# A change to a kernel

A Trainium2 kernel in raw Bass. Each change is traced through the code before it is run; then its result is given, and at the end why.

## The inputs

From the reference program:

~~~python
kernel_name = 'mk_flamingo_gated_d1_seqx_r8_f94d82'
~~~

The reference program's inputs, by name, type and shape:

~~~text
x: float32 [64, 128, 128]
ctx_1024: float32 [64, 77, 128]
g_xattn: float32 [1]
g_ffn: float32 [1]
L0_xattn_Wk: float32 [128, 128]
L0_xattn_Wq: float32 [128, 128]
L0_xattn_Wv: float32 [128, 128]
L0_ffn_sim_matrix: float32 [128, 16]
L0_ffn_gates: float32 [16]
L0_ffn_q_proj: float32 [16, 128, 128]
L0_ffn_k_proj: float32 [16, 128, 128]
L0_ffn_v_proj: float32 [16, 128, 128]
L0_ffn_o_proj: float32 [16, 128, 128]
~~~

## The kernel

This version passes the check below. Parts that the changes do not touch are left out, as marked.

~~~python
from contextlib import ExitStack
import concourse.bass as bass
from concourse import mybir
ALU = mybir.AluOpType
ACT = mybir.ActivationFunctionType
F32 = mybir.dt.float32
F16 = mybir.dt.float16
U32 = mybir.dt.uint32
I32 = mybir.dt.int32
AX_X = mybir.AxisListType.X
ABSMAX = bass.bass_isa.ReduceOp.absmax
P = 128
G = 4
Q, K, V, O = range(4)
EPS = 1e-5
X_UP = 4096.0
W_UP = 16384.0
Z_SLOTS = 4
SUM_SLOTS = 8
SUM_STEPS = 6
GATE_STEPS = 13
EXP_AT = 8
Z_LATE = {0: (10, 11), 1: (12, 13), 2: (14, 15)}
Z_EARLY = {8: (0,), 9: (1,), 10: (2, 3), 11: (4,), 12: (5, 6), 13: (7,), 14: (8,), 15: (9,)}
EARLY = 10
def flamingo_gated_moe_attention(nc, x, ctx_in, g_xattn, g_ffn, Wk, Wq, Wv, sim_matrix, gates,
                                 q_proj, k_proj, v_proj, o_proj, out):
    B, T, C = x.shape
    _, S, _ = ctx_in.shape
    E = sim_matrix.shape[1]
    assert T == P and C == P and E == 16 and B % G == 0
    NG = B // G
    N = G * P
    LOOP = (3, NG - 3)
    CHUNK = B // 4
    RSQRT_C = float(P) ** -0.5
    with ExitStack() as ctx:
        def sb(name, shape, dt=F32):
            return ctx.enter_context(nc.sbuf_tensor(name, shape, dt))
        def psum(name):
            return ctx.enter_context(nc.psum_tensor(name, [P, N], F32))
        def sem(name):
            return ctx.enter_context(nc.semaphore(name))
        x_all = sb("x_all", [P, B, C])
        ctx_g = sb("ctx_g", [S, G, C])
        w_hi = sb("w_hi", [P, 4, E, P], F16)
        w_lo = sb("w_lo", [P, 4, E, P], F16)
# ... lines 48 to 123 left out
        o_hi = sb("o_hi", [P, N], F16)
        o_lo = sb("o_lo", [P, N], F16)
        w_out = sb("w_out", [P, G, E])
        parts = sb("parts", [P, SUM_SLOTS, 4, P])
        acc_p = [psum("acc_q"), psum("acc_k"), psum("acc_v")]
        wb_p = psum("wb")
        y_p = [psum("y0"), psum("y1")]
# ... lines 131 to 136 left out
        out_stored = sem("out_stored")
# ... lines 138 to 198 left out
        oT_ps = sem("oT_ps")
        o_hi_done = sem("o_hi_done")
        o_lo_done = sem("o_lo_done")
        rsum_c_done = sem("rsum_c_done")
        rs_c_done = sem("rs_c_done")
        w_out_done = sem("w_out_done")
        y_ps = sem("y_ps")
        y_scaled = sem("y_scaled")
        sum_step = sem("sum_step")
        block = ctx.enter_context(nc.Block())
        def wait(eng, s, count):
            if not isinstance(count, int) or count > 0:
                eng.wait_ge(s, count)
        def plain(eng):
            eng.sem_inc(passed, 1)
        def cap(groups):
            return min(groups, NG) if isinstance(groups, int) else groups
        def has(g):
            return not isinstance(g, int) or 0 <= g < NG
        def passes(eng, body, loads=()):
            for i in range(-2, LOOP[0]):
                body(i)
            for load in loads:
                eng.wait_ge(load, 16)
            with eng.Fori(LOOP[0], LOOP[1]) as i:
                body(i)
            for i in range(LOOP[1], NG + 2):
                body(i)
        def z_work(i, s):
            late = [(i, e) for e in Z_LATE.get(s, ())] if has(i) else []
            return late + ([(i + 1, e) for e in Z_EARLY.get(s, ())] if has(i + 1) else [])
        def wait_low(eng, g, e):
            if e < EARLY:
                wait(eng, lo_pool, EARLY * g + e + 1)
            else:
                wait(eng, lo_dve, (E - EARLY) * g + e - EARLY + 1)
        def rows(t, g, b):
            return t[:, bass.ds(G * g + b, 1), :].rearrange("p a c -> p (a c)")
        def tok(b):
            return slice(b * P, (b + 1) * P)
        @block.sync
        def _(sp):
            x_v = x.rearrange("b n c -> n b c")
            c_v = ctx_in.rearrange("b s c -> s b c")
            sp.dma_start(x_all[:, 0:CHUNK, :], x_v[:, 0:CHUNK, :]).then_inc(x_in[0], 16)
            for dst, src in ((wq_sb, Wq), (wk_sb, Wk), (wv_sb, Wv), (sim_sb, sim_matrix)):
                sp.dma_start(dst[:], src).then_inc(small_in, 16)
            sp.dma_start(gx[:], g_xattn.partition_broadcast(P)).then_inc(small_in, 16)
            sp.dma_start(gf[:], g_ffn.partition_broadcast(P)).then_inc(small_in, 16)
            sp.dma_start(gates_b[:], gates.partition_broadcast(P)).then_inc(small_in, 16)
            sp.dma_start(ctx_g[:], c_v[:, 0:G, :]).then_inc(ctx_loaded, 16)
            for m, w in enumerate((q_proj, k_proj, v_proj, o_proj)):
                sp.dma_start(stage[:, m], w.rearrange("e c h -> c e h")).then_inc(proj_in[m], 16)
            for c in range(1, 4):
                sp.dma_start(x_all[:, c * CHUNK:(c + 1) * CHUNK, :],
                             x_v[:, c * CHUNK:(c + 1) * CHUNK, :]).then_inc(x_in[c], 16)
            o_v = out.rearrange("b n c -> n b c")
            def load_context(g):
                sp.wait_ge(ctxT_ps, g)
                sp.dma_start(ctx_g[:], c_v[:, bass.ds(G * g, G), :]).then_inc(ctx_loaded, 16)
            def store(g):
                sp.wait_ge(sum_step, G * SUM_STEPS * g + G * SUM_STEPS)
                sp.dma_start(o_v[:, bass.ds(G * g, G), :], x_all[:, bass.ds(G * g, G), :]).then_inc(out_stored, 16)
            for g in range(1, 5):
                load_context(g)
            with sp.Fori(5, NG) as g:
                load_context(g)
                store(g - 5)
            for g in range(NG - 5, NG):
                store(g)
            sp.wait_ge(out_stored, 16 * NG)
        @block.gpsimd
        def _(pool):
            nc.gpsimd.memset(ident[:], 0.0).then_inc(pool_set, 1)
            nc.gpsimd.memset(ident16[:], 0.0).then_inc(pool_set, 1)
            nc.gpsimd.memset(sel[:], 0.0).then_inc(pool_set, 1)
            nc.gpsimd.memset(ones[:], 1.0)
            nc.gpsimd.memset(minus_half[:], -0.5)
            nc.gpsimd.memset(plus_half[:], 0.5)
            nc.gpsimd.iota(iota_i[:], pattern=[[1, E]], base=0, channel_multiplier=0).then_inc(pool_set, 1)
            pool.wait_ge(pool_set, 4)
            for m in (ident, ident16):
                nc.gpsimd.affine_select(out=m[:], in_=m[:], compare_op=ALU.not_equal, fill=1.0, base=0,
                                        pattern=[[-1, P]], channel_multiplier=1)
            nc.gpsimd.affine_select(out=sel[:], in_=sel[:], compare_op=ALU.not_equal, fill=1.0, base=0,
                                    pattern=[[-1, E], [0, P]], channel_multiplier=1).then_inc(pool_set, 1)
            pool.wait_ge(pool_set, 5)
            nc.gpsimd.affine_select(out=sel[:], in_=sel[:], compare_op=ALU.not_equal, fill=1.0, base=-E,
                                    pattern=[[-1, E], [0, P]], channel_multiplier=1).then_inc(consts, 1)
            def setup_norms():
                pool.wait_ge(prep_dve, 3)
                nc.gpsimd.tensor_tensor(sim_nrm[:], sim_sq[:], plus_half[:], ALU.pow).then_inc(nrm_root, 1)
            def setup_max():
                pool.wait_ge(wmax_done, 4)
                nc.gpsimd.partition_all_reduce(wmax_all[:], wmax[:], P, ABSMAX).then_inc(wmax_shared, 1)
            def first_rstd(g):
                wait(pool, bn1_done, 2 * g + 2)
                plain(pool)
                nc.gpsimd.tensor_scalar(rstd1[:], mv1[:, :, 1], EPS, None, ALU.add).then_inc(rstd1_done, 1)
                wait(pool, rstd1_done, 2 * g + 1)
                nc.gpsimd.tensor_tensor(rstd1[:], rstd1[:], minus_half[:], ALU.pow).then_inc(rstd1_done, 1)
            def second_rstd(g):
                wait(pool, bn2_done, 2 * g + 2)
                plain(pool)
                nc.gpsimd.tensor_scalar(rstd2[:], mv2[:, :, 1], EPS, None, ALU.add)
                wait(pool, rnorm_done, g)
                plain(pool)
                nc.gpsimd.tensor_scalar(norm2[:], mv2[:, :, 1], float(C), None, ALU.mult).then_inc(rstd2_done, 1)
                wait(pool, rstd2_done, 2 * g + 1)
                nc.gpsimd.tensor_tensor(rstd2[:], rstd2[:], minus_half[:], ALU.pow).then_inc(rstd2_done, 1)
                nc.gpsimd.tensor_tensor(norm2[:], norm2[:], plus_half[:, 0:G], ALU.pow).then_inc(norm_step, 1)
                wait(pool, norm_step, 2 * g + 1)
                nc.gpsimd.tensor_tensor(norm2[:], norm2[:], rstd2[:], ALU.mult).then_inc(norm_step, 1)
            def body(i):
                g1, g2, gc, gd = i + 2, i + 1, i - 1, i - 2
                if isinstance(i, int) and i == -2:
                    first_rstd(0)
                def z_low(g, e):
                    wait(pool, z_hi_done, E * g + e + 1)
                    nc.gpsimd.tensor_tensor(z[:, 1, e, :], z_full[:, e % Z_SLOTS, :], z[:, 0, e, :],
                                            ALU.subtract).then_inc(lo_pool, 1)
                def sum_pairs(g, k):
                    b, q = divmod(k, E // 4)
                    slot = k % SUM_SLOTS
                    if k in (4, 8, 12):
                        sum_rest(g, b - 1)
                    if q % 2 == 1:
                        wait(pool, y_scaled, 4 * G * g + k + 1)
                        nc.gpsimd.tensor_tensor(parts[:, slot - 1], parts[:, slot - 1], parts[:, slot],
                                                ALU.add).then_inc(sum_step, 1)
                    if k == 4 * G - 1:
                        sum_rest(g, G - 1)
                def sum_rest(g, b):
                    first = 4 * b % SUM_SLOTS
                    n = SUM_STEPS * (G * g + b)
                    wait(pool, sum_step, n + 2)
                    nc.gpsimd.tensor_tensor(parts[:, first], parts[:, first], parts[:, first + 2],
                                            ALU.add).then_inc(sum_step, 1)
                    wait(pool, sum_step, n + 3)
                    nc.gpsimd.tensor_tensor(parts[:, first, 0:2], parts[:, first, 0:2], parts[:, first, 2:4],
                                            ALU.add).then_inc(sum_step, 1)
                    wait(pool, sum_step, n + 4)
                    nc.gpsimd.tensor_tensor(parts[:, first, 0], parts[:, first, 0], parts[:, first, 1],
                                            ALU.add).then_inc(sum_step, 1)
                    wait(pool, sum_step, n + 5)
                    plain(pool)
                    nc.gpsimd.tensor_tensor(rows(x_all, g, b), rows(x_all, g, b), parts[:, first, 0],
                                            ALU.add).then_inc(sum_step, 1)
                for s in range(E):
                    for g, e in z_work(i, s):
                        if e < EARLY:
                            z_low(g, e)
                    if s < 8 and has(gd):
                        sum_pairs(gd, 8 + s)
                    if s >= 9 and has(gc):
                        sum_pairs(gc, s - 9)
                    if s == 8 and has(gc):
                        wait(pool, rsum_c_done, gc + 1)
                        if isinstance(i, int):
                            pool.wait_ge(prep_dve, 6)
                        plain(pool)
                        nc.gpsimd.tensor_scalar(rs_c[:], rsum_c[:], out_scale[:], None,
                                                ALU.mult).then_inc(rs_c_done, 1)
                        wait(pool, rs_c_done, gc + 1)
                        wait(pool, y_scaled, 4 * G * gc)
                        plain(pool)
                        nc.gpsimd.tensor_tensor(w_out[:], w_all[:, bass.ds(G * gc, G), :],
                                                rs_c[:].unsqueeze(2).broadcast_to([P, G, E]),
                                                ALU.mult).then_inc(w_out_done, 1)
                    if s == 11 and has(g1 + 1):
                        first_rstd(g1 + 1)
                    if s == 4 and isinstance(i, int) and i == -2:
                        setup_norms()
                    if s == 13 and isinstance(i, int) and i == -2:
                        setup_max()
                if has(g1):
                    second_rstd(g1)
                if has(gc):
                    sum_pairs(gc, 7)
            passes(pool, body)
        @block.scalar
        def _(act):
            act.wait_ge(small_in, 16 * 7)
            nc.scalar.activation(tanh_x[:], gx[:], ACT.Tanh)
            nc.scalar.activation(tanh_f[:], gf[:], ACT.Tanh)
            nc.scalar.activation(sig[:], gates_b[:], ACT.Sigmoid).then_inc(tanh_done, 1)
            act.wait_ge(tanh_done, 1)
            act.wait_ge(prep_pe, 2)
            nc.scalar.activation(m_qk[:], acc_p[Q][:, 0:P], ACT.Copy)
            nc.scalar.activation(wvT[:], acc_p[K][:, 0:P], ACT.Copy, scale=tanh_x[:]).then_inc(tanh_done, 1)
            def weight_high(m):
                act.wait_ge(prep_dve, 5)
                nc.scalar.activation(w_hi[:, m], stage[:, m], ACT.Copy, scale=w_up[:, m:m + 1]).then_inc(hi_done, 1)
            def z_high(g, e):
                wait(act, z_full_done, E * g + e + 1)
                wait(act, expert_used, E * (g - 1) + e + 1)
                nc.scalar.activation(z[:, 0, e, :], z_full[:, e % Z_SLOTS, :], ACT.Copy).then_inc(z_hi_done, 1)
            def body(i):
                g1, g2, gc = i + 2, i + 1, i - 1
                for s in range(E):
                    if s == E - 1 and has(i):
                        wait(act, cscore_ps, i)
                        wait(act, v_ps, i)
                        for m, dst in enumerate((qT, kT, vT)):
                            wait(act, acc_ps[m], i + 1)
                            nc.scalar.activation(dst[:], acc_p[m][:], ACT.Copy,
                                                 scale=1.0 / (X_UP * W_UP)).then_inc(acc_sb[m], 1)
                    if s == 2 and has(gc):
                        wait(act, cmax_done, 2 * gc + 2)
                        wait(act, cpT_ps, gc)
# ... lines 409 to 416 left out
                    if s == 0 and has(gc):
                        wait(act, v_ps, gc + 1)
                        wait(act, oT_ps, gc)
                        nc.scalar.activation(v_sb[:].rearrange("p b h -> p (b h)"), m0[:],
                                             ACT.Copy).then_inc(v_tok_sb, 1)
                    if s == 2 and has(g2):
                        wait(act, x2T_ps, g2 + 1)
                        wait(act, z_full_done, E * g2)
                        nc.scalar.activation(x2T[:], m0[:], ACT.Copy, scale=X_UP).then_inc(x2T_sb, 1)
                    if s in (3, 6, 8, 10) and isinstance(i, int) and i == -1:
                        weight_high((3, 6, 8, 10).index(s))
                    if s == 3 and has(g1):
                        wait(act, xnT_ps, g1 + 1)
                        wait(act, qxT_ps, g1)
                        nc.scalar.activation(xnT[:], m1[:], ACT.Copy).then_inc(xnT_sb, 1)
                    if s == 5 and has(g2):
                        wait(act, gate_arg_done, g2 + 1)
                        nc.scalar.activation(gate_e[:], gate_arg[:], ACT.Exp).then_inc(gate_exp, 1)
                    if s == 5 and has(gc):
                        wait(act, cpT_ps, gc + 1)
                        wait(act, oT_ps, gc)
                        nc.scalar.activation(pcT[:], m1[:], ACT.Copy).then_inc(cpT_sb, 1)
                    if s == 6 and has(g1):
                        wait(act, qxT_ps, g1 + 1)
                        wait(act, xscore_ps, g1)
                        nc.scalar.activation(qxT[:], m0[:], ACT.Copy, scale=RSQRT_C).then_inc(qxT_sb, 1)
                        wait(act, ctxT_ps, g1 + 1)
                        wait(act, vx_ps, g1)
                        nc.scalar.activation(ctxT[:], m1[:, 0:G * S], ACT.Copy).then_inc(ctxT_sb, 1)
                    if s == 7 and has(g2):
                        wait(act, wT_ps, g2 + 1)
                        wait(act, wb_ps, E * g2)
                        nc.scalar.activation(w_splitT[:], m1[0:2 * E, 0:N // 2].bitcast(F16),
                                             ACT.Copy).then_inc(wT_sb, 1)
                    if s == 8 and has(gc):
                        wait(act, oT_ps, gc + 1)
                        wait(act, y_ps, 4 * G * gc)
                        nc.scalar.activation(o_hi[:], m0[:], ACT.Copy).then_inc(o_hi_done, 1)
                    if s == 9 and has(g1):
                        wait(act, xmax_done, g1 + 1)
# ... lines 457 to 461 left out
                                                        accum_out=sum_x[:, b:b + 1])
                        last.then_inc(xexp_done, 1)
                    if s == 10 and has(g1):
                        wait(act, vx_ps, g1 + 1)
                        wait(act, att_ps, g1)
                        nc.scalar.activation(vx[:], m0[0:S, :], ACT.Copy).then_inc(vx_sb, 1)
                    if s == 12 and has(g1):
                        wait(act, pxT_ps, g1 + 1)
                        nc.scalar.activation(pxT[:], m1[0:S, :], ACT.Copy).then_inc(pxT_sb, 1)
            passes(act, body)
        @block.vector
        def _(dve):
            def stats(g, src, bn, mv, done):
                plain(dve)
                for b in range(G):
                    last = nc.vector.bn_stats(bn[:, b, :], rows(src, g, b))
                last.then_inc(done, 1)
                wait(dve, done, 2 * g + 1)
                plain(dve)
                for b in range(G):
                    last = nc.vector.bn_aggr(mv[:, b, :], bn[:, b, :])
                last.then_inc(done, 1)
            def setup():
                dve.wait_ge(small_in, 16 * 7)
                nc.vector.tensor_tensor(sim_sq[:], sim_sb[:], sim_sb[:], ALU.mult).then_inc(prep_dve, 1)
                dve.wait_ge(consts, 1)
                nc.vector.tensor_copy(iota_f[:], iota_i[:]).then_inc(prep_dve, 1)
                dve.wait_ge(prep_pe, 3)
                nc.vector.tensor_copy(sim_sq[:], acc_p[V][:, 0:E]).then_inc(prep_dve, 1)
            def weight_max(m):
                dve.wait_ge(proj_in[m], 16)
                nc.vector.tensor_reduce(wmax[:, m:m + 1], stage[:, m].rearrange("p e h -> p (e h)"), AX_X,
                                        ALU.max, apply_absolute_value=True).then_inc(wmax_done, 1)
            def setup_weights():
                dve.wait_ge(nrm_root, 1)
                step = prep_chain
                nc.vector.tensor_scalar(sim_nrm[:], sim_nrm[:], 1e-12, None, ALU.max).then_inc(step, 1)
                dve.wait_ge(step, 1)
                nc.vector.reciprocal(sim_nrm[:], sim_nrm[:]).then_inc(step, 1)
                dve.wait_ge(step, 2)
                nc.vector.tensor_tensor(sn[:], sim_sb[:], sim_nrm[:], ALU.mult).then_inc(prep_dve, 1)
                dve.wait_ge(wmax_shared, 1)
                nc.vector.tensor_scalar(wmax_all[:], wmax_all[:], 2.0 ** -60, 2.0 ** 60, ALU.max,
                                        ALU.min).then_inc(step, 1)
                dve.wait_ge(step, 3)
                nc.vector.tensor_scalar(w_pow[:].bitcast(U32), wmax_all[:].bitcast(U32), 0x7F800000, None,
                                        ALU.bitwise_and).then_inc(step, 1)
                dve.wait_ge(step, 4)
                nc.vector.reciprocal(w_up[:], w_pow[:]).then_inc(step, 1)
                nc.vector.tensor_scalar(score_scale[:], w_pow[:, Q:Q + 1], w_pow[:, K:K + 1], RSQRT_C,
                                        ALU.mult, ALU.mult)
                nc.vector.tensor_scalar(out_scale[:], w_pow[:, V:V + 1], w_pow[:, O:O + 1], 1.0 / W_UP,
                                        ALU.mult, ALU.mult).then_inc(step, 1)
                dve.wait_ge(step, 6)
                nc.vector.tensor_scalar(w_up[:], w_up[:], W_UP, None, ALU.mult).then_inc(prep_dve, 1)
                dve.wait_ge(tanh_done, 1)
                nc.vector.tensor_scalar(out_scale[:], out_scale[:], tanh_f[:], None, ALU.mult).then_inc(prep_dve, 1)
            def weight_low(m):
                dve.wait_ge(hi_done, m + 1)
                nc.vector.scalar_tensor_tensor(
                    out=w_lo[:, m].rearrange("p e h -> p (e h)"), in0=stage[:, m].rearrange("p e h -> p (e h)"),
                    scalar=w_up[:, m:m + 1], in1=w_hi[:, m].rearrange("p e h -> p (e h)"),
                    op0=ALU.mult, op1=ALU.subtract).then_inc(lo_done, 1)
            def gate_logits(g):
                def link(ins, n):
                    ins.then_inc(gate_step, 1)
                    dve.wait_ge(gate_step, GATE_STEPS * g + n)
# ... lines 529 to 539 left out
                def link(ins, n):
                    ins.then_inc(gate_step, 1)
                    dve.wait_ge(gate_step, GATE_STEPS * g + n)
# ... lines 543 to 561 left out
                def link(ins, n):
                    ins.then_inc(gate_step, 1)
                    dve.wait_ge(gate_step, GATE_STEPS * g + n)
# ... lines 565 to 576 left out
            def z_scale(g, e):
                n = E * g + e
                wait(dve, wb_ps, n + 1)
                if e >= Z_SLOTS:
                    wait_low(dve, g, e - Z_SLOTS)
                else:
                    wait_low(dve, g - 1, E + e - Z_SLOTS)
                nc.vector.tensor_tensor(z_full[:, e % Z_SLOTS, :], wb_p[:], x2T[:],
                                        ALU.mult).then_inc(z_full_done, 1)
            def z_low(g, e):
                wait(dve, z_hi_done, E * g + e + 1)
                nc.vector.tensor_tensor(z[:, 1, e, :], z_full[:, e % Z_SLOTS, :], z[:, 0, e, :],
                                        ALU.subtract).then_inc(lo_dve, 1)
            def scale_outputs(g, k):
                b, q = divmod(k, E // 4)
                slot = k % SUM_SLOTS
                wait(dve, y_ps, 4 * G * g + k + 1)
                if k == 0:
                    wait(dve, w_out_done, g + 1)
                if q == 0:
                    wait(dve, sum_step, SUM_STEPS * (G * g + b - 1))
                nc.vector.tensor_tensor(parts[:, slot], y_p[k % 2][:].rearrange("p (e c) -> p e c", e=4),
                                        w_out[:, b, 4 * q:4 * q + 4].unsqueeze(2).broadcast_to([P, 4, P]),
                                        ALU.mult).then_inc(y_scaled, 1)
            def normed(g, dst, mv, rstd, done):
                for b in range(G):
                    last = nc.vector.tensor_scalar(dst[:, b, :], rows(x_all, g, b), mv[:, b, 0:1],
                                                   rstd[:, b:b + 1], ALU.subtract, ALU.mult)
                last.then_inc(done, 1)
            def first_stats(g):
                if isinstance(g, int):
                    dve.wait_ge(x_in[g * G // CHUNK], 16)
                wait(dve, rstd1_done, 2 * g)
                stats(g, x_all, bn1, mv1, bn1_done)
            def body(i):
                g1, g2, gc, gd = i + 2, i + 1, i - 1, i - 2
                first, second = isinstance(i, int) and i == -2, isinstance(i, int) and i == -1
                if first:
                    first_stats(0)
                    setup()
                for s in range(E):
                    zs = z_work(i, s)
                    for g, e in zs[:-1]:
                        z_scale(g, e)
                    if s < 8 and has(gd):
                        scale_outputs(gd, 8 + s)
                    if s >= 9 and has(gc):
                        scale_outputs(gc, s - 9)
                    if s == 2 and has(g1):
                        wait(dve, rstd1_done, 2 * g1 + 2)
                        wait(dve, xnT_ps, g1)
                        normed(g1, xn, mv1, rstd1, xn_done)
                    for g, e in zs[-1:]:
                        z_scale(g, e)
                    if s == 0 and has(g2):
                        wait(dve, rstd2_done, 2 * g2 + 2)
                        wait(dve, x2T_ps, g2)
                        normed(g2, x2, mv2, rstd2, x2_done)
                    if s == 1 and has(gc):
# ... lines 636 to 640 left out
                        nc.vector.tensor_scalar(nmax_c[:], nmax_c[:], score_scale[:], None,
                                                ALU.mult).then_inc(cmax_done, 1)
                    if s == 3 and has(g2):
                        wait(dve, norm_step, 2 * g2 + 2)
                        nc.vector.tensor_scalar(rnorm2[:], norm2[:], 1e-12, X_UP, ALU.max,
                                                ALU.mult).then_inc(rnorm_done, 1)
                        wait(dve, rnorm_done, g2 + 1)
                        nc.vector.reciprocal(rnorm2[:], rnorm2[:]).then_inc(rnorm_inv, 1)
# ... lines 649 to 659 left out
                    if s == 8 and has(gc):
                        wait(dve, o_hi_done, gc + 1)
                        nc.vector.tensor_tensor(o_lo[:], m0[:], o_hi[:], ALU.subtract).then_inc(o_lo_done, 1)
                    if s == 9 and has(g1):
                        wait(dve, xscore_ps, g1 + 1)
# ... lines 665 to 680 left out
                    if s == 15 and has(g1):
                        wait(dve, x1_done, g1 + 1)
                        wait(dve, norm_step, 2 * g1)
                        stats(g1, x_all, bn2, mv2, bn2_done)
                    for g, e in zs:
                        if e >= EARLY:
                            z_low(g, e)
                    if s in (2, 3, 10, 12) and first:
                        weight_max((2, 3, 10, 12).index(s))
                    if s == 15 and first:
                        setup_weights()
                    if s in (8, 10, 12, 14) and second:
                        weight_low((8, 10, 12, 14).index(s))
                if has(gc):
                    scale_outputs(gc, 7)
            passes(dve, body, x_in)
        @block.tensor
        def _(pe):
            pe.wait_ge(small_in, 16 * 7)
            pe.wait_ge(consts, 1)
            nc.tensor.matmul(acc_p[Q][:, 0:P], wq_sb[:], wk_sb[:], start=True, stop=True).then_inc(prep_pe, 1)
            nc.tensor.transpose(acc_p[K][:, 0:P], wv_sb[:], ident[:]).then_inc(prep_pe, 1)
            pe.wait_ge(prep_dve, 1)
            nc.tensor.matmul(acc_p[V][:, 0:E], ones[:], sim_sq[:], start=True, stop=True).then_inc(prep_pe, 1)
            def broadcast_weights(g, e):
                n = E * g + e
                if e == 0:
                    wait(pe, wT_sb, g + 1)
                wait(pe, z_full_done, n)
                nc.tensor.matmul(wb_p[:], sel[:, e, :], w_splitT[:], start=True, stop=True).then_inc(wb_ps, 1)
            def out_chunk(g, k):
                b, q = divmod(k, E // 4)
                if k == 0:
                    wait(pe, o_lo_done, g + 1)
                    if isinstance(g, int) and g == 0:
                        pe.wait_ge(lo_done, 4)
                wait(pe, y_scaled, 4 * G * g + k - 1)
                for n, (lhs, rhs) in enumerate(((o_hi, w_hi), (o_hi, w_lo), (o_lo, w_hi))):
                    last = nc.tensor.matmul(y_p[k % 2][:], lhs[:, tok(b)],
                                            rhs[:, O, 4 * q:4 * q + 4, :].rearrange("p e h -> p (e h)"),
                                            start=(n == 0), stop=(n == 2))
                last.then_inc(y_ps, 1)
            def body(i):
                g1, g2, gc, gd = i + 2, i + 1, i - 1, i - 2
                for s in range(E):
                    zs = z_work(i, s)
                    if has(i):
                        if isinstance(i, int) and i == 0 and s == 0:
                            pe.wait_ge(lo_done, 3)
                        wait_low(pe, i, s)
                        for m in (Q, K, V):
                            if s == 0:
                                wait(pe, acc_sb[m], i)
                            for n, (w, half) in enumerate(((w_hi, 0), (w_lo, 0), (w_hi, 1))):
                                last = nc.tensor.matmul(acc_p[m][:], w[:, m, s, :], z[:, half, s, :],
                                                        start=(s == 0 and n == 0), stop=(s == E - 1 and n == 2))
                            if s == E - 1:
# ... lines 738 to 740 left out
                                    broadcast_weights(g, e)
                        if s < E - 1:
                            last.then_inc(expert_used, 1)
                        else:
                            pe.sem_inc(expert_used, 1)
                    else:
                        for g, e in zs[:-1]:
                            broadcast_weights(g, e)
                    if s < 8 and has(gd):
                        out_chunk(gd, 8 + s)
                    if s >= 9 and has(gc):
                        out_chunk(gc, s - 9)
                    for g, e in zs[-1:]:
                        broadcast_weights(g, e)
                    if s == 0 and has(gc):
                        wait(pe, acc_sb[V], gc + 1)
                        wait(pe, x1_done, cap(i + 2))
                        if isinstance(i, int):
                            wait(pe, o_lo_done, gc)
                        for b in range(G):
                            last = nc.tensor.transpose(m0[:, tok(b)], vT[:, tok(b)], ident[:])
                        last.then_inc(v_ps, 1)
                    if s == 1 and has(gc):
# ... lines 764 to 795 left out
                    if s == 6 and has(g1):
# ... lines 797 to 799 left out
                        if not (isinstance(i, int) and i == -2):
                            wait(pe, gate_step, GATE_STEPS * (i + 1) + 1)
                        nc.tensor.matmul(m0[:], m_qk[:], xnT[:], start=True, stop=True).then_inc(qxT_ps, 1)
                        wait(pe, ctx_loaded, 16 * g1 + 16)
                        wait(pe, cpT_sb, cap(i))
# ... lines 805 to 835 left out
                    if s == 10 and has(g1):
                        wait(pe, o_lo_done, cap(i))
                        for b in range(G):
                            last = nc.tensor.matmul(m0[0:S, tok(b)], ctxT[:, b * S:(b + 1) * S], wvT[:],
                                                    start=True, stop=True)
                        last.then_inc(vx_ps, 1)
                    if s == 12 and has(g1):
                        wait(pe, xexp_done, g1 + 1)
                        for b in range(G):
                            last = nc.tensor.transpose(m1[0:S, tok(b)], px[:, b, :], ident[:])
                        last.then_inc(pxT_ps, 1)
                    if s == 14 and has(g1):
                        wait(pe, pxT_sb, g1 + 1)
                        wait(pe, vx_sb, g1 + 1)
                        for b in range(G):
                            last = nc.tensor.matmul(m0[:, tok(b)], pxT[:, tok(b)], vx[:, tok(b)],
                                                    start=True, stop=True)
                        last.then_inc(att_ps, 1)
                if has(gc):
                    out_chunk(gc, 7)
            passes(pe, body)
_INS = ['x', 'ctx_1024', 'g_xattn', 'g_ffn', 'L0_xattn_Wk', 'L0_xattn_Wq', 'L0_xattn_Wv', 'L0_ffn_sim_matrix',
        'L0_ffn_gates', 'L0_ffn_q_proj', 'L0_ffn_k_proj', 'L0_ffn_v_proj', 'L0_ffn_o_proj']
def kernel(**inputs):
    import numpy as _np
    import concourse.bacc as _bacc
    from concourse import mybir as _mybir
    from concourse.bass_utils import run_bass_kernel_spmd as _run
    nc = _bacc.Bacc("TRN2", target_bir_lowering=False, num_devices=1)
    arrays, args = {}, []
    for name in _INS:
        a = _np.ascontiguousarray(inputs[name])
        arrays[f"in_{name}_dram"] = a
        args.append(nc.dram_tensor(f"in_{name}_dram", a.shape, _mybir.dt.from_np(a.dtype), kind="ExternalInput").ap())
    out = nc.dram_tensor("out_dram", arrays["in_x_dram"].shape, _mybir.dt.float32, kind="ExternalOutput").ap()
# ... lines 871 to 874 left out
~~~

## The check

Each version is built for the chip and then run in the instruction-level simulator with its race detector on. The run must end, and the outputs must be finite and agree with the reference within bounds. A version can fail by a data race, a semaphore race, a deadlock, NaN or inf, wrong values, a read of memory that it has not written, or a refusal by the build. The simulator fills memory that was never written with NaN and refuses most reads of bytes that still belong to an earlier tile. The race detector takes semaphore waits and drains, with what follows from them, as order. Queue order serves between TensorE's matmuls and transposes, except in the row-tile case below; on another engine it does not order a compute instruction's write after an earlier compute instruction's read, whatever the distance. It also counts as data races, when nothing orders them, two engines on one PSUM bank and 32-partition quadrant, reads included; two matmuls from different row tiles of one tiling mode into one bank and quadrant; and two Pool instructions in which different Q7 cores both read or both write the same 16 partitions, the cores being counted from each operand's start partition. A wait on an engine's compute instruction covers its earlier compute instructions. Most reads of SBUF or PSUM bytes last written under another tensor's name are refused, padding included.

## Change 1, to the kernel above

~~~diff
--- before.py
+++ after.py
@@ -205,6 +205,8 @@
         y_ps = sem("y_ps")
         y_scaled = sem("y_scaled")
         sum_step = sem("sum_step")
+        end_scaled = sem("end_scaled")
+        end_step = sem("end_step")
         block = ctx.enter_context(nc.Block())
         def wait(eng, s, count):
             if not isinstance(count, int) or count > 0:
@@ -227,6 +229,9 @@
         def z_work(i, s):
             late = [(i, e) for e in Z_LATE.get(s, ())] if has(i) else []
             return late + ([(i + 1, e) for e in Z_EARLY.get(s, ())] if has(i + 1) else [])
+        END = [(NG - 2, 2), (NG - 1, 0), (NG - 1, 2)]
+        END_SCALED = 4 * G * (NG - 2) + 2 * 4
+        END_SUMMED = G * (NG - 2) + 2
         def wait_low(eng, g, e):
             if e < EARLY:
                 wait(eng, lo_pool, EARLY * g + e + 1)
@@ -264,9 +269,15 @@
             with sp.Fori(5, NG) as g:
                 load_context(g)
                 store(g - 5)
-            for g in range(NG - 5, NG):
+            for g in range(NG - 5, NG - 2):
                 store(g)
-            sp.wait_ge(out_stored, 16 * NG)
+            for p, (g, b) in enumerate(END):
+                sp.wait_ge(sum_step, SUM_STEPS * (END_SUMMED + p + 1))
+                sp.wait_ge(end_step, SUM_STEPS * (p + 1))
+                first = G * g if p == 0 else G * g + b
+                sp.dma_start(o_v[:, first:G * g + b + 2, :],
+                             x_all[:, first:G * g + b + 2, :]).then_inc(out_stored, 16)
+            sp.wait_ge(out_stored, 16 * (NG + 1))
         @block.gpsimd
         def _(pool):
             nc.gpsimd.memset(ident[:], 0.0).then_inc(pool_set, 1)
@@ -321,16 +332,14 @@
                     b, q = divmod(k, E // 4)
                     slot = k % SUM_SLOTS
                     if k in (4, 8, 12):
-                        sum_rest(g, b - 1)
+                        sum_rest(g, b - 1, 4 * (b - 1) % SUM_SLOTS, SUM_STEPS * (G * g + b - 1))
                     if q % 2 == 1:
                         wait(pool, y_scaled, 4 * G * g + k + 1)
                         nc.gpsimd.tensor_tensor(parts[:, slot - 1], parts[:, slot - 1], parts[:, slot],
                                                 ALU.add).then_inc(sum_step, 1)
-                    if k == 4 * G - 1:
-                        sum_rest(g, G - 1)
-                def sum_rest(g, b):
-                    first = 4 * b % SUM_SLOTS
-                    n = SUM_STEPS * (G * g + b)
+                    if k == 4 * G - 1 or (k == 7 and isinstance(i, int) and i == NG - 1):
+                        sum_rest(g, b, 4 * b % SUM_SLOTS, SUM_STEPS * (G * g + b))
+                def sum_rest(g, b, first, n):
                     wait(pool, sum_step, n + 2)
                     nc.gpsimd.tensor_tensor(parts[:, first], parts[:, first], parts[:, first + 2],
                                             ALU.add).then_inc(sum_step, 1)
@@ -344,14 +353,30 @@
                     plain(pool)
                     nc.gpsimd.tensor_tensor(rows(x_all, g, b), rows(x_all, g, b), parts[:, first, 0],
                                             ALU.add).then_inc(sum_step, 1)
+                end = isinstance(i, int) and i >= NG
+                def end_sum(pair, n):
+                    g, b = END[pair]
+                    done = SUM_STEPS * (END_SUMMED + pair)
+                    if n in (2, 6):
+                        pool.wait_ge(y_scaled, END_SCALED + 4 * pair + n // 2 + 1)
+                        nc.gpsimd.tensor_tensor(parts[:, n // 2 - 1], parts[:, n // 2 - 1], parts[:, n // 2],
+                                                ALU.add).then_inc(sum_step, 1)
+                    if n == 7:
+                        sum_rest(g, b, 0, done)
                 for s in range(E):
                     for g, e in z_work(i, s):
                         if e < EARLY:
                             z_low(g, e)
                     if s < 8 and has(gd):
-                        sum_pairs(gd, 8 + s)
+                        if end:
+                            end_sum(END.index((gd, 2)), s)
+                        else:
+                            sum_pairs(gd, 8 + s)
                     if s >= 9 and has(gc):
-                        sum_pairs(gc, s - 9)
+                        if end:
+                            end_sum(END.index((gc, 0)), s - 9)
+                        else:
+                            sum_pairs(gc, s - 9)
                     if s == 8 and has(gc):
                         wait(pool, rsum_c_done, gc + 1)
                         if isinstance(i, int):
@@ -360,7 +385,11 @@
                         nc.gpsimd.tensor_scalar(rs_c[:], rsum_c[:], out_scale[:], None,
                                                 ALU.mult).then_inc(rs_c_done, 1)
                         wait(pool, rs_c_done, gc + 1)
-                        wait(pool, y_scaled, 4 * G * gc)
+                        if end:
+                            pool.wait_ge(y_scaled, END_SCALED + 4)
+                            pool.wait_ge(end_scaled, 4)
+                        else:
+                            wait(pool, y_scaled, 4 * G * gc)
                         plain(pool)
                         nc.gpsimd.tensor_tensor(w_out[:], w_all[:, bass.ds(G * gc, G), :],
                                                 rs_c[:].unsqueeze(2).broadcast_to([P, G, E]),
@@ -373,7 +402,9 @@
                         setup_max()
                 if has(g1):
                     second_rstd(g1)
-                if has(gc):
+                if has(gc) and end:
+                    end_sum(END.index((gc, 0)), 7)
+                elif has(gc):
                     sum_pairs(gc, 7)
             passes(pool, body)
         @block.scalar
@@ -393,9 +424,29 @@
                 wait(act, z_full_done, E * g + e + 1)
                 wait(act, expert_used, E * (g - 1) + e + 1)
                 nc.scalar.activation(z[:, 0, e, :], z_full[:, e % Z_SLOTS, :], ACT.Copy).then_inc(z_hi_done, 1)
+            def end_scale(pair, n):
+                if n % 2 == 0:
+                    return
+                g, b = END[pair]
+                q = n // 2
+                act.wait_ge(y_ps, 4 * G * g + 4 * b + n + 1)
+                if n == 1:
+                    act.wait_ge(w_out_done, g + 1)
+                    if pair == 0:
+                        act.wait_ge(sum_step, SUM_STEPS * (G * g + 2))
+                    else:
+                        act.wait_ge(end_step, SUM_STEPS * pair)
+                for j in range(4):
+                    last = nc.scalar.activation(parts[:, 4 + q, j, :], y_p[1][:, tok(j)], ACT.Copy,
+                                                scale=w_out[:, b + 1, 4 * q + j:4 * q + j + 1])
+                last.then_inc(end_scaled, 1)
             def body(i):
                 g1, g2, gc = i + 2, i + 1, i - 1
                 for s in range(E):
+                    if isinstance(i, int) and i >= NG and s < 8:
+                        end_scale(END.index((i - 2, 2)), s)
+                    if isinstance(i, int) and i == NG and s >= 9:
+                        end_scale(END.index((gc, 0)), s - 9)
                     if s == E - 1 and has(i):
                         wait(act, cscore_ps, i)
                         wait(act, v_ps, i)
@@ -468,6 +519,8 @@
                     if s == 12 and has(g1):
                         wait(act, pxT_ps, g1 + 1)
                         nc.scalar.activation(pxT[:], m1[0:S, :], ACT.Copy).then_inc(pxT_sb, 1)
+                if isinstance(i, int) and i == NG:
+                    end_scale(END.index((gc, 0)), 7)
             passes(act, body)
         @block.vector
         def _(dve):
@@ -598,6 +651,34 @@
                 nc.vector.tensor_tensor(parts[:, slot], y_p[k % 2][:].rearrange("p (e c) -> p e c", e=4),
                                         w_out[:, b, 4 * q:4 * q + 4].unsqueeze(2).broadcast_to([P, 4, P]),
                                         ALU.mult).then_inc(y_scaled, 1)
+            def end_outputs(pair, n):
+                g, b = END[pair]
+                q = n // 2
+                if n % 2 == 0:
+                    dve.wait_ge(y_ps, 4 * G * g + 4 * b + n + 1)
+                    if n == 0:
+                        dve.wait_ge(w_out_done, g + 1)
+                        dve.wait_ge(sum_step, SUM_STEPS * (END_SUMMED + pair if pair else END_SUMMED - 1))
+                    nc.vector.tensor_tensor(parts[:, q], y_p[0][:].rearrange("p (e c) -> p e c", e=4),
+                                            w_out[:, b, 4 * q:4 * q + 4].unsqueeze(2).broadcast_to([P, 4, P]),
+                                            ALU.mult).then_inc(y_scaled, 1)
+                if n in (5, 7):
+                    k = 4 if n == 5 else 6
+                    dve.wait_ge(end_scaled, 4 * pair + k - 2)
+                    nc.vector.tensor_tensor(parts[:, k], parts[:, k], parts[:, k + 1], ALU.add).then_inc(end_step, 1)
+                if n == 7:
+                    done = SUM_STEPS * pair
+                    dve.wait_ge(end_step, done + 2)
+                    nc.vector.tensor_tensor(parts[:, 4], parts[:, 4], parts[:, 6], ALU.add).then_inc(end_step, 1)
+                    dve.wait_ge(end_step, done + 3)
+                    nc.vector.tensor_tensor(parts[:, 4, 0:2], parts[:, 4, 0:2], parts[:, 4, 2:4],
+                                            ALU.add).then_inc(end_step, 1)
+                    dve.wait_ge(end_step, done + 4)
+                    nc.vector.tensor_tensor(parts[:, 4, 0], parts[:, 4, 0], parts[:, 4, 1],
+                                            ALU.add).then_inc(end_step, 1)
+                    dve.wait_ge(end_step, done + 5)
+                    nc.vector.tensor_tensor(rows(x_all, g, b + 1), rows(x_all, g, b + 1), parts[:, 4, 0],
+                                            ALU.add).then_inc(end_step, 1)
             def normed(g, dst, mv, rstd, done):
                 for b in range(G):
                     last = nc.vector.tensor_scalar(dst[:, b, :], rows(x_all, g, b), mv[:, b, 0:1],
@@ -611,6 +692,7 @@
             def body(i):
                 g1, g2, gc, gd = i + 2, i + 1, i - 1, i - 2
                 first, second = isinstance(i, int) and i == -2, isinstance(i, int) and i == -1
+                end = isinstance(i, int) and i >= NG
                 if first:
                     first_stats(0)
                     setup()
@@ -619,9 +701,15 @@
                     for g, e in zs[:-1]:
                         z_scale(g, e)
                     if s < 8 and has(gd):
-                        scale_outputs(gd, 8 + s)
+                        if end:
+                            end_outputs(END.index((gd, 2)), s)
+                        else:
+                            scale_outputs(gd, 8 + s)
                     if s >= 9 and has(gc):
-                        scale_outputs(gc, s - 9)
+                        if end:
+                            end_outputs(END.index((gc, 0)), s - 9)
+                        else:
+                            scale_outputs(gc, s - 9)
                     if s == 2 and has(g1):
                         wait(dve, rstd1_done, 2 * g1 + 2)
                         wait(dve, xnT_ps, g1)
@@ -691,7 +779,9 @@
                         setup_weights()
                     if s in (8, 10, 12, 14) and second:
                         weight_low((8, 10, 12, 14).index(s))
-                if has(gc):
+                if has(gc) and end:
+                    end_outputs(END.index((gc, 0)), 7)
+                elif has(gc):
                     scale_outputs(gc, 7)
             passes(dve, body, x_in)
         @block.tensor
@@ -720,8 +810,25 @@
                                             rhs[:, O, 4 * q:4 * q + 4, :].rearrange("p e h -> p (e h)"),
                                             start=(n == 0), stop=(n == 2))
                 last.then_inc(y_ps, 1)
+            def end_chunk(pair, n):
+                g, b = END[pair]
+                q = n // 2
+                if b == 0 and n == 0:
+                    pe.wait_ge(o_lo_done, g + 1)
+                if n % 2 == 0:
+                    pe.wait_ge(y_scaled, END_SCALED + 4 * pair + q)
+                elif pair == 0 and n == 1:
+                    pe.wait_ge(y_scaled, END_SCALED)
+                else:
+                    pe.wait_ge(end_scaled, 4 * pair + q)
+                for m, (lhs, rhs) in enumerate(((o_hi, w_hi), (o_hi, w_lo), (o_lo, w_hi))):
+                    last = nc.tensor.matmul(y_p[n % 2][:], lhs[:, tok(b + n % 2)],
+                                            rhs[:, O, 4 * q:4 * q + 4, :].rearrange("p e h -> p (e h)"),
+                                            start=(m == 0), stop=(m == 2))
+                last.then_inc(y_ps, 1)
             def body(i):
                 g1, g2, gc, gd = i + 2, i + 1, i - 1, i - 2
+                end = isinstance(i, int) and i >= NG
                 for s in range(E):
                     zs = z_work(i, s)
                     if has(i):
@@ -747,9 +854,15 @@
                         for g, e in zs[:-1]:
                             broadcast_weights(g, e)
                     if s < 8 and has(gd):
-                        out_chunk(gd, 8 + s)
+                        if end:
+                            end_chunk(END.index((gd, 2)), s)
+                        else:
+                            out_chunk(gd, 8 + s)
                     if s >= 9 and has(gc):
-                        out_chunk(gc, s - 9)
+                        if end:
+                            end_chunk(END.index((gc, 0)), s - 9)
+                        else:
+                            out_chunk(gc, s - 9)
                     for g, e in zs[-1:]:
                         broadcast_weights(g, e)
                     if s == 0 and has(gc):
@@ -851,7 +964,9 @@
                             last = nc.tensor.matmul(m0[:, tok(b)], pxT[:, tok(b)], vx[:, tok(b)],
                                                     start=True, stop=True)
                         last.then_inc(att_ps, 1)
-                if has(gc):
+                if has(gc) and end:
+                    end_chunk(END.index((gc, 0)), 7)
+                elif has(gc):
                     out_chunk(gc, 7)
             passes(pe, body)
 _INS = ['x', 'ctx_1024', 'g_xattn', 'g_ffn', 'L0_xattn_Wk', 'L0_xattn_Wq', 'L0_xattn_Wv', 'L0_ffn_sim_matrix',
~~~

### Trace

1. The hunks in order.
 - New semaphores `end_scaled`, `end_step`.
 - Constants `END` = [(NG-2,2),(NG-1,0),(NG-1,2)], `END_SCALED` = 16(NG-2)+8, `END_SUMMED` = 4(NG-2)+2.
 - SP: the last two stores become three, the first with 4 rows and the others with 2; final count 16(NG+1).
 - Pool: `sum_rest` takes slot and count; an extra call at k == 7 in i == NG-1; `end_sum`; new waits before `w_out`.
 - ACT: `end_scale` reads `y_p[1]`, writes `parts` 4..7.
 - DVE: `end_outputs` scales `y_p[0]` into `parts` 0..3, then sums slots 4..7 into `x_all` row b+1.
 - PE: `end_chunk` alternates rows b and b+1 between banks y0 and y1.

2. Which trips are "end"? `passes` runs -2..2, Fori 3..NG-4, then NG-3..NG+1. At i = NG: gd = NG-2 (s<8, pair 0), gc = NG-1 (s>=9 gives n 0..6, tail n=7, pair 1). At i = NG+1: gd = NG-1, pair 2; gc = NG has no group. The ACT body calls `END.index((i - 2, 2))` at NG and NG+1, and pair 1 only at i == NG. All four engines agree on the trips.

3. Chunk counts on `y_ps`. Pair 0 uses k 8..15 of group NG-2, pair 1 k 0..7 of NG-1, pair 2 k 8..15. `end_scale` and `end_outputs` wait for `4*G*g + 4*b + n + 1`; with b=2 that is 16g+8+n+1, with b=0 it is 16g+n+1. Each chunk increments once, so the counts match.

4. `y_scaled` before the end: groups through NG-3 give 16(NG-2), group NG-2 k 0..7 gives 8 more, total `END_SCALED`. k 0..6 run at s 9..15 of i = NG-1 and k = 7 at its tail, where `end` is false. Then each pair adds 4 on DVE. All increments are DVE's, in program order.

5. PE bank reuse. Pair 0, n=0 writes y0: it waits END_SCALED+0, meaning all earlier chunks are read. n=1 waits the same count for y1. n=2: q=1, waits END_SCALED+1, the reader of n=0. n=3: `end_scaled` 1, the ACT reader of n=1. Pair 1 n=0: END_SCALED+4, pair 0's four y0 readers. Pair 1 n=1: `end_scaled` 4, pair 0's four ACT readers. Pair 2 n=7: 8+3 = 11, the reader of n=5. Each bank has one reader engine at the end, and its wait covers it, so no two engines meet on a bank. ACT's four activations per chunk carry the increment on the last, which covers the earlier three.

6. Pool sums for the ordinary half. At k=4, `sum_rest(g, 0, 0, 24g)` as before; k=8 gives b-1=1, slot 4, n=6(4g+1). At k=15 b is 3, slot 12%8=4: same as G-1. At i = NG-1, k=7 arises from gc = NG-2 in the tail call, b=1, slot 4, n=6(4(NG-2)+1). Can k=7 occur otherwise in that trip? gd = NG-3 has k 8..15, so no. After it, `sum_step` is 6(4(NG-2)+2) = 6·END_SUMMED. In that trip gd's k=15 finishes NG-3 first.

7. End sums on Pool. n=2 waits END_SCALED+4·pair+2, adds slots 0,1; n=6 waits +4, adds slots 2,3. Each is one step, then `sum_rest` with waits done+2..done+5 and six increments in all. `n//2` = 1 gives slots 0 and 1; 3 gives 2 and 3. The combined first stage waits done+2, which covers both. `sum_step` stays single-writer, Pool.

8. `parts` reuse. DVE pair 0 n=0 writes slot 0, waiting 6(END_SUMMED-1): rows through NG-2's row 0 finished, and row 0 used slots 0..3. Slots 4..7 are row 1's. Slot 1..3 writes follow that wait. Pair 1 waits 6(END_SUMMED+1): pair 0's Pool row complete. Pair 2 waits END_SUMMED+2. ACT pair 0 n=1 writes slots 4,5: waits `SUM_STEPS*(G*g+2)` = 6·END_SUMMED, so row 1 is summed, including the last read of `parts[:, 4, 0]`. Pair 1 waits `end_step` 6, pair 2 waits 12: DVE's final row add of the previous pair.

9. DVE sums in slots 4..7. n=5 waits `end_scaled` 4·pair+2: chunks n=1 and n=3, slots 4 and 5. n=7 waits 4·pair+4: slots 6 and 7. Does DVE order its own steps? Steps at n=5 and n=7 bring done+2, then done+2, +3, +4, +5 are waited: six increments. Could the final add on `x_all` clash with Pool's? Pool touches row b, DVE row b+1; disjoint bytes. Earlier compute accesses to these rows: DVE's own statistics and residual writes, and the `normed` reads. Those end at trips before NG. DVE's waits on `end_scaled` stem from PE matmuls that depend on `o_lo_done` for that group, far behind.
 More directly, did an earlier DVE read of row b+1 complete before DVE's write? `normed(g2)` at g2=NG-1 ends with `x2_done`, whose transpose feeds x2T, z, the projections and o_hi/o_lo, all awaited through `y_ps`. A wait on its chain thus covers it. The in-place read and write is one instruction over identical bytes.

10. `w_out`: Pool's rewrite for group NG-1 occurs at i=NG, s=8, waiting END_SCALED+4 and `end_scaled` 4, both readers of pair 0. DVE and ACT wait `w_out_done` g+1: pair 0 needs NG-1 increments, pair 1 NG. In pair 2, n=0/n=1 ask again, already met. ACT's scale operand is a [P,1] fp32 pointer in SBUF, index b+1 ≤ 3, 4q+j ≤ 15: legal. At i=NG-1, the write for NG-2 uses the ordinary wait 16(NG-2), met.

11. Does queue order deadlock? At i=NG, PE s=0 runs n=0, then V transposes; DVE s=0 scales it. ACT calls `end_scale` first in each s: n=1 at s=1. PE n=1 needs only END_SCALED. PE n=2 needs DVE n=0; PE n=3 needs ACT n=1. ACT s=0 waits `v_ps` NG, issued by PE at s=0 after n=0. ACT s=1 n=1 waits PE s=1 n=1, preceded by PE s=0 only. ACT n=3 at s=3, n=5 at s=5 precede the `pcT` copy at s=5, which PE needs after its s=5 transposes; PE's n=5 needs ACT n=3 only. DVE n=5 waits `end_scaled` 2, from ACT n=3, preceded at s=2 by ACT's softmax waits on `cmax_done` (DVE s=1) and PE scores.
 DVE n=7 at s=7 waits `end_scaled` 4, ACT n=7 at s=7, which needs PE n=7 at s=7, needing `end_scaled` 3. PE's s=5..7 work in part left out, but its ACT inputs precede ACT s=7. Does any PE item at s ≤ 7 need DVE beyond s=7? The softmax inputs come from ACT s=2; `rsum_c` lies in unseen DVE lines.

12. After s=8: ACT copies `o_hi`, waiting `oT_ps` and `y_ps` `4*G*gc` = all pair 0 chunks. DVE makes `o_lo` at s=8, also overwriting its old bytes: PE's pair 0 matmuls finish before `y_ps` 16(NG-1), reached through `o_hi_done`. PE pair 1 n=0 at s=9 waits `o_lo_done` NG. Pool at s=8 waits `end_scaled` 4, which DVE's own n=7 also needed. ACT pair 1 n=1 at s=10 waits `end_step` 6, completed by DVE at s=7. DVE pair 1 n=0 at s=9 waits Pool's pair 0 row at s=7. The tail n=7 is last on all engines. No cycle shows.

13. Stores. The first end store at p=0 covers rows 4(NG-2)..4(NG-2)+3: `sum_step` 6(END_SUMMED+1) covers rows 0,1 and 2; `end_step` 6 covers row 3. p=1 stores rows 0,1 of NG-1, p=2 rows 2,3. Counts 6(END_SUMMED+2), 12 and so on. Stores total: NG-5 in the loop, 3 after it, 3 ends = NG+1, matching 16(NG+1). For ordinary g ≤ NG-3 the threshold 24g+24 is unchanged, and no `sum_step` increments moved away from those.

14. Arithmetic: DVE reduces odd rows in Pool's old tree, ((0+1)+(2+3)) and so on. ACT Copy with a scale and fp32 output matches the multiply. `out_scale` is inside `w_out`. What orders ACT's `y_p[1]` use against DVE's earlier reads there? PE n=1 waited END_SCALED before refilling. Pool tensors in `end_sum` and before it touch all partitions from start 0, and their own chain is awaited; consecutive pair sums n=2, n=6 touch disjoint slots. The n=2 sum's slots follow previous row sums through DVE's gated writes. The operand start quadrant is 0 throughout.

15. Weighing: no fault found; unseen softmax lines leave some doubt about queue cycles. The riskiest new access is ACT's write of `parts` 4..7 at pair 0, closed by `act.wait_ge(sum_step, SUM_STEPS * (G * g + 2))`, which the early k == 7 `sum_rest` satisfies. The forecast is a pass.

Verdict before the run: it passes the check (chance of passing: 84 in 100).

### Result

The version passed the check.

## Why change 1 passed

A near version deadlocked:

~~~text
DeadlockException: Deadlock detected!
simulate(): machine quiescent with 33 timeline(s) still parked — deadlock:
  core 0 I-118: parked on SemWait { wait: SyncWait { sync_type: semaphore, id: 184, ant_name: Some("sum_step"), wait_mode: sem_ge_imm, wait_value: Some(354), wait_reg: None }, receive_overhead_ns: 0 }
  core 0 I-1700: parked on SemWait { wait: SyncWait { sync_type: semaphore, id: 184, ant_name: Some("sum_step"), wait_mode: sem_ge_imm, wait_value: Some(348), wait_reg: None }, receive_overhead_ns: 8 }
[cut]
~~~

From that version to this one:

~~~diff
--- before.py
+++ after.py
@@ -338,5 +338,5 @@
                         nc.gpsimd.tensor_tensor(parts[:, slot - 1], parts[:, slot - 1], parts[:, slot],
                                                 ALU.add).then_inc(sum_step, 1)
-                    if k == 4 * G - 1:
+                    if k == 4 * G - 1 or (k == 7 and isinstance(i, int) and i == NG - 1):
                         sum_rest(g, b, 4 * b % SUM_SLOTS, SUM_STEPS * (G * g + b))
                 def sum_rest(g, b, first, n):
~~~

The easiest place to break is row 1 of group NG-2. `sum_rest` for a row normally runs at the next row's first chunk (`if k in (4, 8, 12)`). For that row the next chunk, k = 8, falls in trip NG, where Pool calls `end_sum` instead. The added `k == 7 and isinstance(i, int) and i == NG - 1` runs it one trip earlier and brings `sum_step` to 6·END_SUMMED.

The near version lacks that clause. Its parked values, 348 = 6·58 and 354 = 6·59, fit NG = 16 (inferred), END_SUMMED = 58. The 348 wait is likely ACT's `act.wait_ge(sum_step, SUM_STEPS * (G * g + 2))`, and 354 SP's first end store.

By the code, row 1's two pair sums leave 342 + 2 = 344. DVE's gate of 342 is met, so Pool's n = 2 sum makes 345. PE n = 3 then needs `end_scaled` 1, which parked ACT never gives. Pool's n = 6 sum needs later chunks, so 348 is out of reach.

The rule comes from the code: a `wait_ge` must have enough increments issued without depending on the waiter. The message shows the stop.

The trace in hindsight. The forecast was right. Step 6 decided it: it counted `sum_step` to 6·END_SUMMED after the k = 7 call. Step 8 tied ACT's pair 0 gate to that value, and step 15 named this as the riskiest access and its closing line, the one the near version breaks. One detail is false: step 8 says that ACT's pair 0 n = 1 writes slots 4 and 5, but `parts[:, 4 + q, j, :]` with q = 0 is slot 4 alone, and slot 5 is written at n = 3, behind the same gate. The other steps hold. Step 11 left open the `rsum_c` and softmax order in omitted lines, and step 9's residual writes also rest there. The pass settles the queue-cycle doubt for the simulator run; on a chip it is not run.

To carry over. When a special tail replaces a loop's last trips, list the work that the old next trip did for the previous item, and check that every later wait count still receives those increments.
